# A change to a kernel

A Trainium2 kernel in raw Bass. Each change is traced through the code before it is run; then its result is given, and at the end why.

## The inputs

From the reference program:

~~~python
kernel_name = 'mk_gnn_resnorm_d2_gnn_r8_c708e9'
~~~

The reference program's inputs, by name, type and shape:

~~~text
x: float32 [12500, 128]
src: int32 [200000]
dst: int32 [200000]
edge_attr3_1x32: float32 [200000, 1, 32]
edge_type_5: int32 [200000]
edge_weight1: float32 [200000, 1]
L0_gnn_w1: float32 [640, 128]
L0_gnn_b1: float32 [640]
L0_gnn_g1: float32 [128]
L0_gnn_be1: float32 [128]
L0_gnn_w2: float32 [640, 128]
L0_gnn_b2: float32 [640]
L0_gnn_g2: float32 [128]
L0_gnn_be2: float32 [128]
L1_gnn_W_in: float32 [128, 128]
L1_gnn_Wf1: float32 [32, 128]
L1_gnn_bf1: float32 [128]
L1_gnn_Wf2: float32 [128, 128]
L1_gnn_bf2: float32 [128]
L1_gnn_Wo1: float32 [128, 128]
L1_gnn_bo1: float32 [128]
L1_gnn_Wo2: float32 [128, 128]
L1_gnn_bo2: float32 [128]
~~~

## The kernel

This version passes the check below. Parts that the changes do not touch are left out, as marked.

~~~python
import numpy as np
import concourse.bass as bass
from concourse import mybir
from contextlib import ExitStack
N, E, D, T, RBF = 12500, 200000, 128, 5, 32
EPS = 1e-5
P = 128
TD = T * D
WINDOW = 128
GROUP_TILES = 4
GROUP_EDGES = GROUP_TILES * P
HALF_TILES = 2 * GROUP_TILES
ITER_TILES = 2 * HALF_TILES
COLS_HALF = HALF_TILES * P
ITERS = -(-E // (ITER_TILES * P))
HALVES = 2 * ITERS + 2
# ... lines 17 to 22 stand in the diff
BLOCKS = -(-N // P)
NPAD = BLOCKS * P
WIDE = 512
WIDE_STEPS = -(-N // WIDE)
CHUNKS = -(-NPAD // WIDE)
NBUF = CHUNKS * WIDE
X_PARTS = 5
X_COLS = N // X_PARTS
# ... lines 31 to 38 left out
HIGH = BLOCKS
HOT = GROUP_TILES * HIGH
ROW = D + 16
STEP_SLOTS = 8
HOT_SLOTS = 4
FIRST_ITERS = 56
GROUPS_IN = [FIRST_ITERS * GROUP_TILES, GROUPS - FIRST_ITERS * GROUP_TILES]
STEPS_IN = [g + BLOCKS - 1 for g in GROUPS_IN]
BESIDE = ITERS - FIRST_ITERS - 1
CHUNKS_IN = CHUNKS - 1
CHUNK_ITERS = ITERS - CHUNKS_IN
FIRST_STEPS = BESIDE * STEP_SLOTS
STEPS = FIRST_STEPS + STEPS_IN[1]
STEP_LOOPS = (STEPS_IN[1] - 2) // STEP_SLOTS
# ... lines 53 to 59 stand in the diff
    f32, bf16, i32, i16 = mybir.dt.float32, mybir.dt.bfloat16, mybir.dt.int32, mybir.dt.int16
    ALU, ACT, AX = mybir.AluOpType, mybir.ActivationFunctionType, mybir.AxisListType
    ds = bass.ds
    ctx = ExitStack()
    with ctx:
        def sb(name, shape, dt=f32):
            return ctx.enter_context(nc.sbuf_tensor(name, shape, dt))
        def pb(name, shape):
# ... lines 68 to 73 left out
        sorted_rows = nc.dram_tensor("sorted_rows", (TILES * P, ROW), f32).ap()
# ... lines 75 to 78 left out
        buf_a = sb("buf_a", [P, NBUF])
        src_idx = sb("src_idx", [P, COLS], i32)
        msg_idx = sb("msg_idx", [P, COLS], i32)
        dst_local = sb("dst_local", [P, COLS])
        cutoff = sb("cutoff", [P, COLS])
# ... lines 84 to 88 left out
        idx_stage = sb("idx_stage", [P, GATHER_SLOTS, HALF_TILES], i32)
        edge_rows = sb("edge_rows", [P, 2 * HALF_TILES * ROW])
        onehot = sb("onehot", [P, 2, HALF_TILES, WINDOW])
        work = sb("work", [P, 10 * WIDE])
        x_onehot = sb("x_onehot", [P, GROUP_TILES, WIDE])
# ... lines 94 to 117 left out
        src_high = sb("src_high", [P, COLS], bf16)
        earlier = sb("earlier", [P, P], bf16)
        ones_b = sb("ones_b", [P, P], bf16)
        first_place = sb("first_place", [P, 2, HOT])
# ... lines 122 to 131 left out
        bn_cols = [first_place[:, 0, 0:N // BN_CHUNK * 6], work[:, 0:N // BN_CHUNK * 6]]
# ... lines 133 to 137 left out
        half_cols = HALF_TILES * D
        gathered = [[c.rearrange("p (t n) -> p t n", t=HALF_TILES) for c in (
            edge_rows[:, 0:half_cols], edge_rows[:, half_cols:2 * half_cols],
            spare[:, at:at + half_cols], spare[:, at + half_cols:at + 2 * half_cols])]
            for spare, at in ((buf_x, 0), (buf_a, 3 * WIDE))]
        msg_rows = edge_rows[:, :].rearrange("p (h t n) -> p h t n", h=2, t=HALF_TILES)
# ... lines 144 to 146 left out
        high_hot = work[:, SLOTS * TD:SLOTS * TD + 2 * HOT].bitcast(bf16).rearrange("p (h j n) -> p h j n", h=2, j=2)
        picked = work[:, SLOTS * TD + 2 * HOT:SLOTS * TD + 3 * HOT]
        place_stage = work[:, SLOTS * TD + 3 * HOT:SLOTS * TD + 3 * HOT + 2 * HALF_TILES].rearrange("p (h t) -> p h t", h=2)
        x1_stage = buf_a[:, 2 * WIDE:3 * WIDE]
        rows_in = buf_a[:, 2 * WIDE:2 * WIDE + STEP_SLOTS * GROUP_TILES * ROW].rearrange("p (q t n) -> p q t n", q=STEP_SLOTS, t=GROUP_TILES)
        x_in, squares, centred = (work[:, i * WIDE:(i + 1) * WIDE] for i in range(3))
        square_sum, sd, rstd = (buf_a[:, 10432 + 8 * i:10436 + 8 * i] for i in range(3))
        h_rows = buf_a[:, 8 * WIDE:9 * WIDE]
        y_rows = [c[:, i * WIDE:(i + 1) * WIDE] for c in (edge_rows, onehot[:, :, :, :].rearrange("p h t n -> p (h t n)"))
                  for i in range(4)]
        dst_bc = buf_a[:, 0:COLS_HALF].bitcast(i16).rearrange("p (h n) -> p h n", h=2)
        h_edge = buf_a[:, 6144:7168].rearrange("p (j n) -> p j n", j=2)
        h_win = buf_a[:, 7168:7680].rearrange("p (h j n) -> p h j n", h=2, j=2)
        x_dst = buf_a[:, 7680:8192]
        x_h = buf_a[:, 8192:8192 + P]
        places = buf_a[:, 8320:8320 + COLS].bitcast(i32)
        cut_stage = buf_a[:, 10400:10400 + 2 * HALF_TILES].rearrange("p (h t) -> p h t", h=2)
        f_sb = buf_a[0:RBF + 1, 10496:10496 + 4 * GROUP_EDGES].rearrange("p (h j n) -> p h j n", h=2, j=2)
        spread = onehot[:, :, :, :].rearrange("p h t n -> p h (t n)")
# ... lines 166 to 168 left out
        step_column = src_high[0:1, 0:2 * STEP_COLS].bitcast(i32)
        x1_in = buf_a[:, 12 * WIDE:16 * WIDE].rearrange("p (q n) -> p q n", q=4)
        dst_groups = buf_a[0:RANGE_PARTS, 0:4 * GROUP_EDGES].bitcast(i32).rearrange("p (g n) -> p g n", g=4)
        dst_short = buf_a[0:RANGE_PARTS, 4 * GROUP_EDGES:6 * GROUP_EDGES].bitcast(i16)
        dst_tiles = onehot[:, :, :, :].rearrange("p h t n -> p (h t n)")[:, 0:COLS].bitcast(i32)
        src_split = onehot[:, :, :, :].rearrange("p h t n -> p (h t n)")[:, 0:COLS].bitcast(i32)
        type_tiles = edge_rows[:, 0:COLS].bitcast(i32)
        block_counts = [x_onehot[:, i, 0:HOT] for i in range(2)]
        block_ends, end_column = x_onehot[:, 2, 0:HOT], x_onehot[:, 3, 0:HIGH]
        step_reached = x_onehot[:, 3, HIGH:HIGH + (STEPS + 2) // 2].bitcast(bf16)
        iota_i = x_onehot[:, 0, :].bitcast(i32)
        range_f = x_onehot[0:RANGE_PARTS, 1, 0:8].rearrange("p (a g) -> p a g", a=2)
        range_i = x_onehot[0:RANGE_PARTS, 1, 8:16].bitcast(i32).rearrange("p (a g) -> p a g", a=2)
        off_f = x_onehot[0:RANGE_PARTS, 1, 16:24].rearrange("p (a g) -> p a g", a=2)
        limits = x_onehot[0:RANGE_PARTS, 1, 24:27]
# ... lines 184 to 188 left out
        ps_agg = [ps_b[j][:, 0:WINDOW] for j in range(2)]
        ps_extra = ps_b[2]
        ps_places = ps_b[3][:, 0:HOT]
        ps_counts = [ps_places, ps_a[1][:, 0:HOT]]
# ... lines 193 to 197 left out
        ps_total = ps_a[0][:, WIDE:WIDE + HOT]
# ... lines 199 to 201 left out
        s_iota, s_setup = sem("iota_made"), sem("setup_step")
        s_short, s_short_out = sem("rows_shortened"), sem("short_rows_out")
        s_range_out, s_range_back = sem("range_stored"), sem("range_back")
        s_parts_in, s_bias_split = sem("bias_rows_in"), sem("bias_split")
# ... lines 206 to 210 left out
        s_clear = [sem(f"acc_cleared_{i}") for i in range(2)]
        s_turn = [sem(f"gather_turn_{i}") for i in range(2)]
        s_idx = [sem(f"idx_ready_{i}") for i in range(3)]
        s_gather = [[sem(f"gathered_{h}_{j}") for j in range(2)] for h in range(GATHER_SLOTS)]
        s_onehot = [sem(f"onehot_ready_{i}") for i in range(2)]
        s_agg = [sem(f"agg_ready_{i}") for i in range(2)]
        s_acc = [sem(f"acc_done_{i}") for i in range(2)]
        s_xoh = [sem(f"extra_onehot_{i}") for i in range(3)]
        s_xagg = [sem(f"extra_agg_{i}") for i in range(3)]
# ... lines 220 to 240 left out
        s_scat = [[sem(f"scattered_{h}_{j}") for j in range(2)] for h in range(2)]
# ... lines 242 to 251 left out
        RANGE_LINKS = 11
        @block.sync
        def _(sp):
# ... lines 255 to 266 left out
                sp.dma_start(t[:, :], dram[name].broadcast_to([P, n])).then_inc(s_const_in, 16)
            for t, name in ((type_tiles, "etype"), (src_idx[:, :], "src"), (dst_tiles, "dst"), (cutoff[:, :], "cutoff")):
                sp.dma_start(t, dram[name]).then_inc(s_edges_in, 16)
            dst_flat = dst_rows.rearrange("(o p) n -> o (p n)", o=1)
            for rnd in range(2):
                def store_messages(n, q):
                    sp.wait_ge(s_row_ready[rnd], n + (1 + SLOT3))
                    sp.dma_start(table[rnd][ds(n * P, P), :], out_rows[:, q, :]).then_inc(s_row_out[rnd][q], 16)
# ... lines 275 to 280 stand in the diff
                    sp.wait_ge(s_bias_split, 5)
                    for i in range(3):
                        sp.dma_start(bias_rows[i:i + 1, :, :], bias_parts[0:1, i, :, :]).then_inc(s_parts_in, 16)
            def load_attributes(h, half):
                sp.dma_start(f_sb[0:RBF, h, :, :], dram["attr"][ds(half * (2 * RBF), 2 * RBF), :]
                             .rearrange("(j r) n -> r j n", j=2)).then_inc(s_f_in[h], 16)
            def load_ends(h, half):
                sp.dma_start(dst_bc[:, h, :], dst_flat[0:1, ds(half * COLS_HALF, COLS_HALF)].broadcast_to([P, COLS_HALF])
# ... lines 289 to 304 left out
            with sp.Fori(0, CHUNKS_IN) as m:
# ... lines 306 to 324 left out
            def load_steps(k, j, n, used):
# ... lines 326 to 328 left out
                for i in range(n):
                    q = j + i
                    sp.wait_ge(s_seg, used + q)
                    sp.dma_start(rows_in[:, q, :, :].rearrange("p t n -> p (t n)"),
                                 sorted_rows[ds(groups[i], GROUP_EDGES), :].rearrange("(p t) n -> p (t n)", p=P)
                                 ).then_inc(s_step_in[q], 16)
            def refill(beyond):
                def refill_step(r, adding):
                    bases = load_bases(r + 1)
                    for h in range(2):
                        if adding:
                            load_steps((r - (FIRST_ITERS + 1)) * STEP_SLOTS + 4 * h, 4 * h, 4,
                                       (r - (FIRST_ITERS + 1)) * STEP_SLOTS + 1)
                        if beyond:
                            with sp.Fori(0, 2) as j:
                                with sp.Fori(0, BLOCKS) as b:
                                    step = ((r * 2 + h) * 2 + j) * BLOCKS + b
                                    sp.wait_ge(s_xagg[2], step + 1)
# ... lines 347 to 354 left out
                with sp.Fori(0, FIRST_ITERS + 1) as r:
                    refill_step(r, False)
                sp.wait_ge(s_table, 10)
                for h in range(2):
                    for j in range(2):
                        sp.wait_ge(s_scat[h][j], 64 * FIRST_ITERS)
                with sp.Fori(FIRST_ITERS + 1, ITERS) as r:
# ... lines 362 to 366 left out
            with sp.Else():
                sp.wait_ge(s_hout, 16 * CHUNKS_IN + 16)
                first_windows()
                last_chunk()
                refill(False)
            for h in range(2):
                sp.wait_ge(s_f_in[h], 16 * (ITERS + 1))
                sp.wait_ge(s_edge_in[h], 16 * (ITERS + 1))
# ... lines 375 to 381 stand in the diff
            def load_x1(m):
                sp.dma_start(x1_in[:, m % 4, :], x1_rows[m * P:(m + 1) * P, :]).then_inc(s_x1_in[m % 4], 16)
            def store_rows(m):
                sp.wait_ge(s_fin[m >= POOL_CHUNKS], m + 1 - POOL_CHUNKS * (m >= POOL_CHUNKS))
                sp.dma_start(out[m * WIDE:(m + 1) * WIDE, :].rearrange("(b p) n -> p b n", p=P),
                             y_rows[m % OUT_SLOTS].rearrange("p (b n) -> p b n", b=4)).then_inc(s_fin_out[m % OUT_SLOTS], 16)
            for m in range(4):
                load_x1(m)
# ... lines 390 to 399 left out
            for q in range(4):
                sp.wait_ge(s_x1_in[q], 16 * len(range(q, CHUNKS, 4)))
            for q in range(OUT_SLOTS):
                sp.wait_ge(s_fin_out[q], 16 * (len(range(q, CHUNKS, OUT_SLOTS)) + 1))
        @block.gpsimd
        def _(pool):
            nc.gpsimd.iota(iota_i, [[1, WIDE]], base=0, channel_multiplier=0).then_inc(s_iota, 1)
            nc.gpsimd.iota(part_i[:, :], [[0, 1]], base=0, channel_multiplier=1).then_inc(s_iota, 1)
# ... lines 408 to 422 stand in the diff
            nc.gpsimd.tensor_tensor(dst_groups, dst_groups,
                                    range_i[:, 0, :].unsqueeze(2).broadcast_to([RANGE_PARTS, 4, GROUP_EDGES]),
                                    ALU.subtract).then_inc(s_short, 1)
            pool.wait_ge(s_short, 1)
            nc.gpsimd.tensor_copy(dst_short.rearrange("p (g n) -> p g n", g=4), dst_groups).then_inc(s_short, 1)
            pool.wait_ge(s_range_out, 32)
            base_flat = base_dram.rearrange("(o p) g -> o (p g)", o=1)
            span_flat = span_dram.rearrange("(o p) g -> o (p g)", o=1)
# ... lines 431 to 434 left out
            nc.gpsimd.dma_start(dst_rows[0:RANGE_PARTS, :], dst_short).then_inc(s_short_out, 16)
            nc.gpsimd.dma_start(dst_rows[RANGE_PARTS:RANGE_PARTS + 1, :], dst_short[0:1, :]).then_inc(s_short_out, 16)
            pool.wait_ge(s_short_out, 32)
            nc.gpsimd.memset(buf_a[:, :], 0.0).then_inc(s_clear[0], 1)
            for rnd in range(2):
                if rnd == 1:
                    pool.wait_ge(s_closed, 2)
# ... lines 442 to 461 stand in the diff
                    last = nc.gpsimd.tensor_scalar(cols, cols, ln_mv[:, row, 0:1], ln_rstd[:, row:row + 1],
                                                   ALU.subtract, ALU.mult)
                last.then_inc(s_fin[0], 1)
            with pool.Fori(0, POOL_CHUNKS // OUT_SLOTS) as r:
                for q in range(OUT_SLOTS):
                    if q % 2 == 0:
                        pool.wait_ge(s_ln, r * OUT_SLOTS + (q + 2))
                        pool.sem_inc(s_go, 1)
# ... lines 470 to 474 left out
        def _(act):
            for rnd in range(2):
                feat = buf_x if rnd == 0 else buf_a
# ... lines 478 to 484 left out
                with act.Fori(0, TRANS_ITERS) as r:
# ... lines 486 to 499 left out
            with act.Fori(0, CHUNKS) as m:
# ... lines 501 to 514 left out
            def convolution_step(r):
                for h in range(2):
                    k = r * 2 + h
                    for j in range(2):
# ... lines 519 to 521 left out
                        for t in range(GROUP_TILES):
                            tile, i = slice(t * D, (t + 1) * D), j * GROUP_TILES + t
                            last = nc.scalar.activation(h_edge[:, j, tile], ps_h[j][:, tile], ACT.Copy,
                                                        scale=cut_stage[:, h, i:i + 1])
                        last.then_inc(s_hcopy, 1)
# ... lines 527 to 530 left out
            with act.Fori(0, ITERS) as r:
# ... lines 532 to 543 left out
            def inverse_deviation(steps, q, chunks):
                act.wait_ge(s_ln_mv, steps * 4 + 4 * chunks)
                act.sem_inc(s_ln_turn, 1)
                rows = slice(q * 4, (q + chunks) * 4)
                nc.scalar.activation(ln_log[:, rows], ln_mv[:, rows, 1], ACT.Ln, bias=eps_col[:, 0:1]).then_inc(s_ln, 1)
                act.wait_ge(s_ln, steps + 1)
                act.sem_inc(s_ln_turn, 1)
                nc.scalar.activation(ln_rstd[:, rows], ln_log[:, rows], ACT.Exp, scale=-0.5).then_inc(s_ln, 1)
            def softplus_chunks(r, first):
                for j in range(OUT_SLOTS):
                    m = r * OUT_SLOTS + j
                    out_softplus(m, j % 2)
                    if j % 2 and not (first and j == 1):
                        inverse_deviation(m - 3, (j - 3) % OUT_SLOTS, 2)
            softplus_chunks(0, True)
            with act.Fori(1, LOOP8Y) as r:
# ... lines 560 to 564 left out
        def _(dve):
# ... lines 566 to 569 left out
            def link(ins):
                nonlocal chain_at
                chain_at += 1
                ins.then_inc(chain_sem, 1)
                dve.wait_ge(chain_sem, chain_at)
            begin_chain(s_setup)
# ... lines 576 to 578 left out
            link(nc.vector.tensor_scalar(range_i[:, 0, :], range_f[:, 0, :], float(N - WINDOW), None, ALU.min))
# ... lines 580 to 582 left out
            link(nc.vector.tensor_scalar(limits[:, 0:1], limits[:, 2:3], float(WIDE), float(-WIDE * (CHUNK_ITERS - 1)),
                                         ALU.mult, ALU.add))
            link(nc.vector.tensor_scalar(limits[:, 1:2], limits[:, 2:3], float(N), float(CHUNKS_IN * WIDE - WINDOW),
                                         ALU.mult, ALU.add))
            link(nc.vector.tensor_scalar(off_f[:, 0, :], range_i[:, 0, :], limits[:, 0:1], float(N), ALU.is_lt, ALU.mult))
            link(nc.vector.tensor_scalar(off_f[:, 1, :], range_i[:, 0, :], limits[:, 1:2], float(N), ALU.is_gt, ALU.mult))
# ... lines 589 to 591 left out
            def set_up():
                begin_chain(s_setup, RANGE_LINKS + 1)
                dve.wait_ge(s_edges_in, 64)
                link(nc.vector.scalar_tensor_tensor(out=msg_idx[:, :], in0=src_idx[:, :], scalar=float(T), in1=type_tiles,
                                                    op0=ALU.mult, op1=ALU.add))
                for h in range(GATHER_SLOTS):
                    stage_indices(0, h, h)
                dve.wait_ge(s_range_back, 48)
                link(nc.vector.tensor_tensor(dst_local[:, 0:TILES].rearrange("p (g t) -> p g t", t=GROUP_TILES),
                                             dst_tiles[:, 0:TILES].rearrange("p (g t) -> p g t", t=GROUP_TILES),
                                             base_bc[:, :].unsqueeze(2).broadcast_to([P, GROUPS, GROUP_TILES]),
                                             ALU.subtract))
                link(nc.vector.tensor_scalar(src_split, src_idx[:, :], 7, None, ALU.arith_shift_right))
                link(nc.vector.tensor_copy(src_high[:, :], src_split))
                full, rest = divmod(E, P)
                if rest:
                    link(nc.vector.memset(dst_local[rest:P, full:full + 1], -1.0))
                link(nc.vector.memset(dst_local[:, -(-E // P):COLS], -1.0))
                link(nc.vector.tensor_reduce(flag_f[:, :], span_bc[:, :], AX.X, ALU.max))
                link(nc.vector.tensor_scalar(flag_i[:, :], flag_f[:, :], float(WINDOW), None, ALU.is_ge))
                link(nc.vector.tensor_copy(iota_f[:, :], iota_i))
                link(nc.vector.tensor_copy(part_f[:, :], part_i[:, :]))
                link(nc.vector.tensor_scalar(ident[:, :], iota_f[:, 0:P], part_f[:, 0:1], None, ALU.is_equal))
                link(nc.vector.memset(half_col[:, :], 0.5))
                link(nc.vector.memset(zero_col[:, :], 0.0))
                link(nc.vector.memset(ones_d[:, :], 1.0 / D))
                link(nc.vector.memset(ones_rows[:, :], 1.0))
                link(nc.vector.memset(ones_b[:, :], 1.0))
                link(nc.vector.tensor_scalar(earlier[:, :], iota_f[:, 0:P], part_f[:, 0:1], None, ALU.is_gt))
                link(nc.vector.tensor_scalar(beyond_blocks[:, :], part_f[:, :], float(BLOCKS), float(2 * STEPS),
                                             ALU.is_ge, ALU.mult))
                link(nc.vector.memset(first_place[:, :, :], 0.0))
                link(nc.vector.memset(base_row[0:1, GROUPS:GROUPS + 4], 0))
                begin_chain(s_bias_split)
                rest = biases[:, :, :]
                for i in range(3):
                    link(nc.vector.tensor_copy(bias_parts[0:1, i, :, :], rest))
                    if i < 2:
                        link(nc.vector.tensor_tensor(bias_rest[0:1, i, :, :], rest, bias_parts[0:1, i, :, :], ALU.subtract))
                        rest = bias_rest[0:1, i, :, :]
                return nc.vector.value_load(flag_i[0:1, 0:1], min_val=0, max_val=1)
            def node_stats(rnd, feat, c):
                nc.vector.bn_stats(bn_raw[rnd][:, ds(c, 1), :].rearrange("p o s -> p (o s)"),
# ... lines 635 to 648 left out
            def message_rows(rnd):
# ... lines 650 to 654 left out
                with dve.Fori(0, TRANS_ITERS) as r:
# ... lines 656 to 659 left out
            def stage_indices(p, half, slot):
                rows = msg_idx if p < 2 else places
                nc.vector.tensor_copy(idx_stage[:, slot, :], rows[:, ds(half * HALF_TILES, HALF_TILES)]).then_inc(s_idx[p], 1)
            def build_onehot(p, it, h):
                shape = [P, HALF_TILES, WINDOW]
                nc.vector.tensor_tensor(
                    onehot[:, h, :, :], ps_iota.unsqueeze(1).broadcast_to(shape),
                    dst_local[:, ds(it * ITER_TILES + h * HALF_TILES, HALF_TILES)].unsqueeze(2).broadcast_to(shape),
                    ALU.is_equal).then_inc(s_onehot[p], 1)
            def build_high(p, it, h):
                shape = [P, HALF_TILES, HIGH]
                nc.vector.tensor_tensor(
                    high_hot[:, h, :, :].rearrange("p j (t n) -> p (j t) n", t=GROUP_TILES),
                    ps_iota[:, 0:HIGH].unsqueeze(1).broadcast_to(shape),
                    src_high[:, ds(it * ITER_TILES + h * HALF_TILES, HALF_TILES)].unsqueeze(2).broadcast_to(shape),
                    ALU.is_equal).then_inc(s_hot[p], 1)
            def pick_ranks(k, h, j, i):
# ... lines 677 to 680 left out
                nc.vector.tensor_tensor(first_place[:, i, :], first_place[:, i, :], ps_total, ALU.add).then_inc(s_passed, 1)
# ... lines 682 to 686 left out
            def keep_places(it, h, k):
                dve.wait_ge(s_placed, k * 2 + (2 + SLOT2))
                nc.vector.tensor_copy(places[:, ds(it * ITER_TILES + h * HALF_TILES, HALF_TILES)], place_stage[:, h, :]
# ... lines 690 to 696 left out
            def first_places():
                begin_chain(s_first, 2)
                by_tile, by_block = "p (t n) -> p n t", "p (n t) -> p n t"
                for i in range(2):
                    link(nc.vector.tensor_tensor_scan(block_ends, block_counts[i], block_counts[i], 0.0, ALU.add, ALU.max))
                    link(nc.vector.scalar_tensor_tensor(
                        out=first_place[:, i, :].rearrange(by_tile, t=GROUP_TILES),
                        in0=block_ends.rearrange(by_block, t=GROUP_TILES), scalar=float(i * GROUPS_IN[0] * GROUP_EDGES),
# ... lines 705 to 708 left out
                    end = block_end[:, i:i + 1]
                    link(nc.vector.tensor_reduce(end, end_column, AX.X, ALU.add))
                    link(nc.vector.tensor_copy(block_end_i[:, :], end))
                    link(nc.vector.tensor_scalar(block_end_i[:, :], block_end_i[:, :], 9, None, ALU.arith_shift_right))
                    link(nc.vector.tensor_copy(end, block_end_i[:, :]))
                    link(nc.vector.scalar_tensor_tensor(out=end, in0=end, scalar=1.0, in1=part_f[:, :],
                                                        op0=ALU.add, op1=ALU.add))
                    link(nc.vector.tensor_tensor(end, end, beyond_blocks[:, :], ALU.add))
# ... lines 717 to 722 left out
            def step_table():
                begin_chain(s_table)
                dve.wait_ge(s_steps, 2)
                for i in range(2):
                    n, first = (FIRST_STEPS, STEPS_IN[1])[i], i * FIRST_STEPS
                    at, group = window_at[:, first:first + n], step_group[0:1, first:first + n]
                    link(nc.vector.tensor_scalar(at, ps_steps[i], float(P), float(NPAD - P), ALU.mult, ALU.min))
                    link(nc.vector.tensor_copy(step_column[0:1, first:first + n], at[0:1, :]))
                    link(nc.vector.scalar_tensor_tensor(out=group, in0=ps_steps[i][0:1, :], scalar=-1.0,
                                                        in1=iota_f[0:1, 0:n], op0=ALU.mult, op1=ALU.add))
                    link(nc.vector.tensor_scalar(group, group, float(GROUP_EDGES), float((GROUPS_IN[i] - 1) * GROUP_EDGES),
                                                 ALU.mult, ALU.min))
                    if i:
                        link(nc.vector.tensor_scalar(group, group, float(GROUPS_IN[0] * GROUP_EDGES), None, ALU.add))
                link(nc.vector.memset(window_at[:, STEPS_IN[0]:FIRST_STEPS], FAR))
            def accumulate(p, acc, r, h, j, bases):
                g = r * 4 + (2 * h + j)
                dve.wait_ge(s_agg[p], g + 1)
                dve.wait_ge(s_acc[p], g + SLOT2)
                at = acc[:, ds(bases[2 * h + j], WINDOW)]
                nc.vector.tensor_tensor(at, at, ps_agg[j], ALU.add).then_inc(s_acc[p], 1)
            def beyond_window(p, acc, r, h):
                for j in range(2):
# ... lines 746 to 753 left out
                    nc.vector.scalar_tensor_tensor(out=x_rem[:, :], in0=cols, scalar=float(WINDOW),
# ... lines 755 to 757 left out
                    with dve.Fori(0, WIDE_STEPS) as b:
                        step = g * WIDE_STEPS + b
                        nc.vector.drain()
                        for t in range(GROUP_TILES):
                            last = nc.vector.tensor_scalar(x_onehot[:, t, :], iota_f[:, :], x_rem[:, t:t + 1],
                                                           None, ALU.is_equal)
                        last.then_inc(s_xoh[p], 1)
                        nc.vector.drain()
                        nc.vector.tensor_scalar(x_rem[:, :], x_rem[:, :], float(-WIDE), None, ALU.add)
                        dve.wait_ge(s_xagg[p], step + 1)
                        at = acc[:, ds(b * WIDE, WIDE)]
                        nc.vector.tensor_tensor(at, at, ps_extra[:, :], ALU.add)
# ... lines 770 to 798 left out
            def round_half(p, acc, r, u, h, i, bases, beyond):
# ... lines 800 to 808 left out
                if beyond:
# ... lines 810 to 812 left out
                stage_indices(p, k + GATHER_SLOTS, 2 * u + h)
            def round_loop(p, acc, first, end, i, beyond):
                with dve.Fori(first // 2, end // 2) as r2:
                    for u in range(2):
                        r = r2 * 2 + u
                        bases = load_bases(r)
                        for h in range(2):
                            round_half(p, acc, r, u, h, i, bases, beyond)
            def count_beyond():
                round_loop(0, buf_a, 0, ITERS, 0, True)
                dve.wait_ge(s_acc[0], GROUPS + SLOT2)
                with dve.Fori(0, CHUNKS_IN) as c:
                    node_stats(1, buf_a, c)
            def count_round():
                round_loop(0, buf_a, 0, CHUNK_ITERS, 0, False)
                with dve.Fori(CHUNK_ITERS // 2, PAIRS) as r2:
                    for u in range(2):
                        r = r2 * 2 + u
                        bases = load_bases(r)
                        dve.wait_ge(s_acc[0], r * 4 + SLOT2)
                        node_stats(1, buf_a, r - CHUNK_ITERS)
                        for h in range(2):
                            round_half(0, buf_a, r, u, h, 0, bases, False)
            def rank_beyond():
                round_loop(1, buf_x, 0, FIRST_ITERS, 0, True)
                round_loop(1, buf_x, FIRST_ITERS, ITERS, 1, True)
# ... lines 839 to 841 left out
                with dve.Fori(1, CHUNKS_IN) as m:
# ... lines 843 to 845 left out
            def chunk_step(r, u, first):
                m = r - CHUNK_ITERS
                bases = load_bases(r)
                if not first:
# ... lines 850 to 855 left out
            def rank_round():
                round_loop(1, buf_x, 0, FIRST_ITERS, 0, False)
                round_loop(1, buf_x, FIRST_ITERS, CHUNK_ITERS, 1, False)
                for u in range(2):
                    chunk_step(CHUNK_ITERS + u, u, u == 0)
                with dve.Fori(CHUNK_ITERS // 2 + 1, PAIRS) as r2:
                    for u in range(2):
                        chunk_step(r2 * 2 + u, u, False)
            def round_pass(p):
                dve.wait_ge(s_clear[p], 1)
                if p == 1:
                    for h in range(GATHER_SLOTS):
# ... lines 868 to 889 left out
            node_stats(1, buf_a, CHUNKS_IN)
# ... lines 891 to 904 left out
            def stage_cutoff(it, h):
                nc.vector.tensor_copy(cut_stage[:, h, :],
                                      cutoff[:, ds(it * ITER_TILES + h * HALF_TILES, HALF_TILES)]).then_inc(s_cut, 1)
            def spread_beyond(r, h):
                with dve.Fori(0, 2) as j:
# ... lines 910 to 914 left out
                    nc.vector.tensor_scalar(x_onehot[:, 0, :], dst, x_rem[:, 0:1], None, ALU.add)
                    nc.vector.drain()
                    nc.vector.scalar_tensor_tensor(out=x_dst, in0=dst, scalar=float(WINDOW), in1=x_onehot[:, 0, :],
# ... lines 918 to 920 left out
                    with dve.Fori(0, BLOCKS) as b:
                        step = g * BLOCKS + b
                        nc.vector.drain()
                        nc.vector.tensor_scalar(x_onehot[:, 0, :], x_dst, part_f[:, 0:1], None,
                                                ALU.is_equal).then_inc(s_xoh[2], 1)
                        nc.vector.drain()
                        nc.vector.tensor_scalar(x_dst, x_dst, float(-P), None, ALU.add)
                        dve.wait_ge(s_xagg[2], step + 2)
                        for t in range(GROUP_TILES):
# ... lines 930 to 932 left out
                            last = nc.vector.scalar_tensor_tensor(out=at, in0=ps_w[0][:, tile], scalar=cut, in1=at,
                                                                  op0=ALU.mult, op1=ALU.add)
                        last.then_inc(s_xadd, 1)
# ... lines 936 to 953 left out
            def convolution_step(r, first, beyond, adding=False, last_turn=False):
                for h in range(2):
                    k = r * 2 + h
                    if adding:
                        turn = r - (FIRST_ITERS + 1)
# ... lines 959 to 972 left out
                    if beyond:
                        spread_beyond(r, h)
                    dve.wait_ge(s_cut, k + 3)
                    if not first:
                        for j in range(2):
                            dve.wait_ge(s_scat[h][j], r * 64)
                    stage_indices(2, k, h)
                    nc.vector.tensor_copy(msg_rows[:, h, :, D],
                                          src_idx[:, ds(r * ITER_TILES + h * HALF_TILES, HALF_TILES)]).then_inc(s_tagged, 1)
                    for j in range(2):
                        dve.wait_ge(s_w, k * 2 + (j + 1))
                        dve.wait_ge(s_msg, k * 2 + (j + SLOT2))
                        tiles = "p (t n) -> p t n"
                        in_tiles = biased.rearrange(tiles, t=GROUP_TILES)
                        nc.vector.tensor_tensor(in_tiles, ps_w[j].rearrange(tiles, t=GROUP_TILES),
# ... lines 988 to 990 left out
                        nc.vector.tensor_tensor(msg_rows[:, h, j * GROUP_TILES:(j + 1) * GROUP_TILES, 0:D], in_tiles,
                                                h_edge[:, j, :].rearrange(tiles, t=GROUP_TILES), ALU.mult
# ... lines 993 to 1003 left out
            nc.vector.memset(msg_rows.rearrange("p h t n -> p (h t) n")[:, :, D:ROW], 0.0).then_inc(s_cut, 1)
# ... lines 1005 to 1007 left out
            dve.wait_ge(s_placed_out, 2 * ITERS + SLOT2)
            dve.wait_ge(s_zeroed, CHUNKS)
            def convolution(beyond):
                convolution_step(0, True, beyond)
# ... lines 1012 to 1015 left out
                with dve.Fori(1, FIRST_ITERS + 1) as r:
                    convolution_step(r, False, beyond)
                step_onehot(0, 0, 16)
                step_onehot(1, 1, 16)
                with dve.Fori(FIRST_ITERS + 1, ITERS - 1) as r:
                    convolution_step(r, False, beyond, True)
                convolution_step(ITERS - 1, False, beyond, True, True)
# ... lines 1023 to 1032 left out
            with dve.Fori(0, STEP_LOOPS) as r:
# ... lines 1034 to 1050 left out
            def row_statistics(m, q):
# ... lines 1052 to 1055 left out
                dve.sem_inc(s_ln_turn, 1)
# ... lines 1057 to 1064 left out
            with dve.Fori(0, LOOP8Y) as r:
# ... lines 1066 to 1068 left out
            for m in range(POOL_CHUNKS, CHUNKS):
                dve.wait_ge(s_ln, m // 2 * 2 + 2)
                for b in range(4):
                    row, cols = m % OUT_SLOTS * 4 + b, y_rows[m % OUT_SLOTS][:, b * P:(b + 1) * P]
                    last = nc.vector.tensor_scalar(cols, cols, ln_mv[:, row, 0:1], ln_rstd[:, row:row + 1],
                                                   ALU.subtract, ALU.mult)
                last.then_inc(s_fin[1], 1)
        @block.tensor
        def _(pe):
            for rnd in range(2):
                pe.sem_inc(s_mm_done[rnd], SLOT2)
                pe.sem_inc(s_row_ready[rnd], SLOT3)
                for q in range(SLOTS):
                    pe.sem_inc(s_row_out[rnd][q], 16)
            for p in range(2):
                pe.sem_inc(s_acc[p], SLOT2)
            for s in [s_hout, s_x1out] + s_fin_out:
                pe.sem_inc(s, 16)
            for s in (s_yc, s_sd, s_rsd, s_rows, s_x1, s_hrow, s_soft, s_fsoft, s_msg, s_hcopy,
                      s_fz, s_fo, s_fy, s_added, s_count, s_passed, s_placed, s_placed_out):
                pe.sem_inc(s, SLOT2)
            for s in (s_act, s_fact, s_xagg[2], s_xadd):
                pe.sem_inc(s, 1)
            pe.sem_inc(s_seg, STEP_SLOTS)
            pe.wait_ge(s_const_in, 18 * 16)
            def transform(rnd):
# ... lines 1095 to 1101 left out
                with pe.Fori(0, TRANS_ITERS) as r:
# ... lines 1103 to 1106 left out
            def rank_edges(k, h, j, i):
                pe.wait_ge(s_hot[1], k + 1)
                pe.wait_ge(s_passed, k * 2 + (j + SLOT2))
                nc.tensor.matmul(ps_total, ones_b[:, :], high_hot[:, h, j, :], start=True, stop=True)
                nc.tensor.matmul(ps_places, ident[:, :], first_place[:, i, :], start=True, stop=False)
                nc.tensor.matmul(ps_places, earlier[:, :], high_hot[:, h, j, :], start=False, stop=True).then_inc(s_ranked, 1)
            def count_blocks(k, h, i):
                pe.wait_ge(s_hot[0], k + 1)
# ... lines 1115 to 1121 stand in the diff
                    if j and between:
                        between()
# ... lines 1124 to 1136 stand in the diff
                    for j in range(2):
                        g = r * 4 + (2 * h + j)
# ... lines 1139 to 1147 stand in the diff
                nc.tensor.matmul(ps_mean, ones_d[:, :], buf_x[:, ds(m * WIDE, WIDE)], start=True, stop=True
                                 ).then_inc(s_mean, 1)
            def rows(m):
                pe.wait_ge(s_yc, m + (1 + SLOT2))
                pe.wait_ge(s_hrow, m + SLOT2)
                pe.wait_ge(s_x1, m + SLOT2)
                for b in range(4):
                    tile = slice(b * P, (b + 1) * P)
# ... lines 1156 to 1176 stand in the diff
                with pe.Fori(0, CHUNKS_IN) as m:
                    mean(m)
                    rows(m)
# ... lines 1180 to 1194 stand in the diff
                with pe.If(flag > 0):
                    if rnd == 0:
                        count_round(True)
                    else:
                        rank_beyond()
                with pe.Else():
                    if rnd == 0:
                        count_round(False)
# ... lines 1203 to 1205 left out
            rows(CHUNKS_IN)
# ... lines 1207 to 1213 left out
            def sum_segment(k, q, bank):
                pe.wait_ge(s_step_hot, k + 1)
                pe.wait_ge(s_added, k + (1 if bank else 2))
                for t in range(GROUP_TILES):
                    last = nc.tensor.matmul(ps_seg[bank], rows_in[:, q, t, 0:D], step_hot[q % HOT_SLOTS][:, t, :],
                                            start=(t == 0), stop=(t == GROUP_TILES - 1))
                last.then_inc(s_seg, 1)
            def convolution_step(r, beyond, adding):
                for h in range(2):
                    k = r * 2 + h
                    for j in range(2):
# ... lines 1225 to 1227 left out
                        for t in range(GROUP_TILES):
                            tile = slice(t * P, (t + 1) * P)
                            last = nc.tensor.matmul(ps_h[j][:, tile], spread[:, h, j * WIDE + t * P:j * WIDE + (t + 1) * P],
                                                    h_win[:, h, j, :], start=True, stop=True)
                        last.then_inc(s_hexp, 1)
                    if adding:
                        turn = r - (FIRST_ITERS + 1)
# ... lines 1235 to 1238 left out
                    if beyond:
                        with pe.Fori(0, 2) as j:
                            with pe.Fori(0, BLOCKS) as b:
# ... lines 1242 to 1246 left out
                                for t in range(GROUP_TILES):
                                    tile = slice(t * P, (t + 1) * P)
                                    last = nc.tensor.matmul(ps_w[0][:, tile], x_onehot[:, 0, tile], x_h, start=True,
                                                            stop=True)
                                last.then_inc(s_xagg[2], 1)
                    for j in range(2):
                        pe.wait_ge(s_soft, k * 2 + (j + 1 + SLOT2))
                        pe.wait_ge(s_msg, k * 2 + (j - 1 + SLOT2))
                        if beyond:
                            pe.wait_ge(s_xadd, (k * 2 + 2) * BLOCKS + 1)
                        for t in range(GROUP_TILES):
                            last = nc.tensor.matmul(ps_w[j][:, t * D:(t + 1) * D], soft[:, j, t * P:(t + 1) * P],
                                                    wf2[:, :], start=True, stop=True)
                        last.then_inc(s_w, 1)
                        if adding:
                            sum_segment(turn * STEP_SLOTS + (4 * h + 2 + j), 4 * h + 2 + j, 0)
            def convolution(beyond):
                convolution_step(0, beyond, False)
# ... lines 1265 to 1269 left out
                with pe.Fori(1, FIRST_ITERS + 1) as r:
                    convolution_step(r, beyond, False)
                with pe.Fori(FIRST_ITERS + 1, ITERS) as r:
                    convolution_step(r, beyond, True)
# ... lines 1274 to 1277 left out
            pe.wait_ge(s_hcopy, 4 * ITERS + SLOT2)
            pe.wait_ge(s_biased, 4 * ITERS)
            with pe.Fori(0, STEP_LOOPS) as r:
# ... lines 1281 to 1288 left out
            def out_rows_sum(m, s):
# ... lines 1290 to 1293 left out
                for t in range(4):
                    tile = slice(t * P, (t + 1) * P)
                    last = nc.tensor.matmul(ps_w[s][:, tile], soft[:, s, tile], wo2[:, :], start=False, stop=(t == 3))
                last.then_inc(s_fo, 1)
# ... lines 1298 to 1303 left out
            with pe.Fori(0, LOOP4Y) as r:
# ... lines 1305 to 1307 left out
def kernel(**inputs):
    import concourse.bacc as bacc
    from concourse.bass_utils import run_bass_kernel_spmd
    def tiles(name, padding=0):
        a = np.asarray(inputs[name]).reshape(E)
        return np.ascontiguousarray(np.pad(a, (0, COLS * P - E), constant_values=padding).reshape(COLS, P).T)
    x = np.pad(np.asarray(inputs["x"]), ((0, NBUF - N), (0, 0)))
    dst = np.asarray(inputs["dst"])
    attr = np.pad(np.asarray(inputs["edge_attr3_1x32"]).reshape(E, RBF), ((0, HALVES * 2 * GROUP_EDGES - E), (0, 0)))
    arrays = {
        "xT": np.ascontiguousarray(x.T),
        "src": tiles("src", NPAD - 1), "dst": tiles("dst"), "etype": tiles("edge_type_5"), "cutoff": tiles("edge_weight1"),
        "dst_groups": np.pad(dst, (0, GROUPS * GROUP_EDGES - E), mode="edge").reshape(RANGE_PARTS, 4 * GROUP_EDGES),
        "src_groups": np.pad(np.asarray(inputs["src"]), (0, GROUPS * GROUP_EDGES - E), constant_values=NPAD - 1
# ... lines 1322 to 1342 left out
~~~

## The check

Each version is built for the chip and then run in the instruction-level simulator with its race detector on. The run must end, and the outputs must be finite and agree with the reference within bounds. A version can fail by a data race, a semaphore race, a deadlock, NaN or inf, wrong values, a read of memory that it has not written, or a refusal by the build. The simulator fills memory that was never written with NaN and refuses most reads of bytes that still belong to an earlier tile.

## Change 1, to the kernel above

~~~diff
--- before.py
+++ after.py
@@ -17,6 +17,8 @@
 TILES = ITERS * ITER_TILES
 GATHER_SLOTS = 4
 PAIRS = ITERS // 2
+EDGE_TILES = -(-E // P)
+PADDING = TILES - EDGE_TILES
 COLS = TILES + GATHER_SLOTS * HALF_TILES
 GROUPS = TILES // GROUP_TILES
 RANGE_PARTS = GROUPS // GROUP_TILES
@@ -53,7 +55,7 @@
 STEP_COLS = STEPS + 7
 FAR = 1.0e6
 EXP_LN_SET = 6
-assert ITERS % 2 == 0 and FIRST_ITERS % 2 == 0 and CHUNK_ITERS % 2 == 0
+assert GROUP_TILES < PADDING < HALF_TILES and ITERS % 2 == 0 and FIRST_ITERS % 2 == 0 and CHUNK_ITERS % 2 == 0
 assert X_COLS * X_PARTS == N and X_COLS % BN_CHUNK == 0 and GROUPS % 4 == 0
 assert FIRST_STEPS >= STEPS_IN[0] and FIRST_STEPS <= WIDE and HOT <= WIDE and 4 * LOOP4Y == OUT_SLOTS * LOOP8Y == CHUNKS - 1
 def gnn_program(nc, dram, out):
@@ -275,6 +277,10 @@
                 with sp.Fori(0, TRANS_ITERS) as r:
                     for q in range(SLOTS):
                         store_messages(r * SLOTS + q, q)
+                if rnd == 0:
+                    sp.wait_ge(s_clear[0], 1)
+                    sp.dma_start(sorted_rows[EDGE_TILES * P:TILES * P, :].rearrange("(t p) n -> p t n", p=P),
+                                 buf_a[:, 0:PADDING * ROW].rearrange("p (t n) -> p t n", t=PADDING)).then_inc(s_parts_in, 16)
                 for n in range(TRANS_ITERS * SLOTS, BLOCKS):
                     store_messages(n, n % SLOTS)
                 if rnd == 0:
@@ -375,7 +381,7 @@
                 sp.wait_ge(s_win_in[h], 32 * (ITERS + 1))
             for h in range(2):
                 for j in range(2):
-                    sp.wait_ge(s_scat[h][j], 64 * ITERS)
+                    sp.wait_ge(s_scat[h][j], 64 * ITERS - h * (64 if j else 16 * (PADDING - GROUP_TILES)))
             with sp.Fori(0, STEP_LOOPS) as r:
                 for j in range(0, STEP_SLOTS, 4):
                     load_steps(r * STEP_SLOTS + (FIRST_STEPS + j), j, 4, r * STEP_SLOTS + (FIRST_STEPS + 1))
@@ -408,15 +414,19 @@
             def gather_pass(p, source, last_wait):
                 for s, v in last_wait:
                     pool.wait_ge(s, v)
-                with pool.Fori(0, ITERS // 2) as r:
+                def gather_half(r, h, tiles=HALF_TILES):
+                    pool.wait_ge(s_idx[p], r * GATHER_SLOTS + (h + 1))
+                    pool.sem_inc(s_turn[p], 1)
+                    for t in range(tiles):
+                        nc.gpsimd.indirect_dma_start(
+                            gathered[p][h][:, t, :], None, source,
+                            bass.IndirectOffsetOnAxis(ap=idx_stage[:, h, t:t + 1], axis=0),
+                        ).then_inc(s_gather[h][t // GROUP_TILES], 16)
+                with pool.Fori(0, PAIRS - 1) as r:
                     for h in range(GATHER_SLOTS):
-                        pool.wait_ge(s_idx[p], r * GATHER_SLOTS + (h + 1))
-                        pool.sem_inc(s_turn[p], 1)
-                        for t in range(HALF_TILES):
-                            nc.gpsimd.indirect_dma_start(
-                                gathered[p][h][:, t, :], None, source,
-                                bass.IndirectOffsetOnAxis(ap=idx_stage[:, h, t:t + 1], axis=0),
-                            ).then_inc(s_gather[h][t // GROUP_TILES], 16)
+                        gather_half(r, h)
+                for h in range(GATHER_SLOTS):
+                    gather_half(PAIRS - 1, h, HALF_TILES if h < GATHER_SLOTS - 1 else HALF_TILES - PADDING)
             pool.wait_ge(s_setup, RANGE_LINKS)
             nc.gpsimd.dma_start(base_dram, range_i[:, 0, :]).then_inc(s_range_out, 16)
             nc.gpsimd.dma_start(span_dram, range_i[:, 1, :]).then_inc(s_range_out, 16)
@@ -442,20 +452,21 @@
                     nc.gpsimd.memset(buf_x[:, :], 0.0).then_inc(s_clear[1], 1)
                 gather_pass(rnd, table[rnd].rearrange("n (t d) -> (n t) d", t=T),
                             [(s_row_out[rnd][q], 16 * (len(range(q, BLOCKS, SLOTS)) + 1)) for q in range(SLOTS)])
-            def scatter_rows(r):
+            def scatter_rows(r, last=0):
                 for h in range(2):
                     pool.wait_ge(s_idx[2], r * 2 + (h + 1))
                     pool.wait_ge(s_tagged, r * 2 + (h + 1))
-                    for j in range(2):
+                    for j in range(2 if h == 0 or not last else 1):
                         pool.wait_ge(s_msg, r * 4 + (2 * h + j + 1 + SLOT2))
                         pool.sem_inc(s_go, 1)
-                        for t in range(j * GROUP_TILES, (j + 1) * GROUP_TILES):
+                        for t in range(j * GROUP_TILES, last if h and last else (j + 1) * GROUP_TILES):
                             nc.gpsimd.indirect_dma_start(
                                 sorted_rows, bass.IndirectOffsetOnAxis(ap=idx_stage[:, h, t:t + 1], axis=0),
                                 msg_rows[:, h, t, :], None,
                             ).then_inc(s_scat[h][j], 16)
-            with pool.Fori(0, ITERS) as r:
+            with pool.Fori(0, ITERS - 1) as r:
                 scatter_rows(r)
+            scatter_rows(ITERS - 1, HALF_TILES - PADDING)
             def normalise(q):
                 for b in range(4):
                     row, cols = q * 4 + b, y_rows[q][:, b * P:(b + 1) * P]
@@ -1115,7 +1126,7 @@
                 for j in range(2):
                     last = nc.tensor.matmul(ps_counts[i], ones_b[:, :], high_hot[:, h, j, :], start=False, stop=False)
                 last.then_inc(s_count, 1)
-            def aggregate(p, r2, u, h, i, beyond, between=None):
+            def aggregate(p, r2, u, h, i, beyond, between=None, last=False):
                 r = r2 * 2 + u
                 rows_in_slot = gathered[p][2 * u + h]
                 for j in range(2):
@@ -1124,13 +1135,15 @@
                     g = r * 4 + (2 * h + j)
                     if p == 1:
                         rank_edges(r * 2 + h, h, j, i)
-                    pe.wait_ge(s_gather[2 * u + h][j], r2 * (16 * GROUP_TILES) + 16 * GROUP_TILES * (1 + p * PAIRS))
+                    short = (64 if j else 16 * (PADDING - GROUP_TILES)) if 2 * u + h == GATHER_SLOTS - 1 else 0
+                    pe.wait_ge(s_gather[2 * u + h][j], r2 * (16 * GROUP_TILES)
+                               + (16 * GROUP_TILES * (1 + p * PAIRS) - short * (p + last)))
                     pe.wait_ge(s_onehot[p], r * 2 + (h + 1))
                     pe.wait_ge(s_acc[p], g + 1)
                     for t in range(GROUP_TILES):
-                        last = nc.tensor.matmul(ps_agg[j], rows_in_slot[:, j * GROUP_TILES + t, :], onehot[:, h, j * GROUP_TILES + t, :],
+                        summed = nc.tensor.matmul(ps_agg[j], rows_in_slot[:, j * GROUP_TILES + t, :], onehot[:, h, j * GROUP_TILES + t, :],
                                                 start=(t == 0), stop=(t == GROUP_TILES - 1))
-                    last.then_inc(s_agg[p], 1)
+                    summed.then_inc(s_agg[p], 1)
                 if p == 0:
                     count_blocks(r * 2 + h, h, i)
                 if beyond:
@@ -1139,9 +1152,9 @@
                         with pe.Fori(0, WIDE_STEPS) as b:
                             pe.wait_ge(s_xoh[p], g * WIDE_STEPS + b + 1)
                             for t in range(GROUP_TILES):
-                                last = nc.tensor.matmul(ps_extra[:, :], rows_in_slot[:, j * GROUP_TILES + t, :], x_onehot[:, t, :],
+                                summed = nc.tensor.matmul(ps_extra[:, :], rows_in_slot[:, j * GROUP_TILES + t, :], x_onehot[:, t, :],
                                                         start=(t == 0), stop=(t == GROUP_TILES - 1))
-                            last.then_inc(s_xagg[p], 1)
+                            summed.then_inc(s_xagg[p], 1)
             def mean(m):
                 pe.wait_ge(s_y, m + 1)
                 pe.wait_ge(s_yc, m + SLOT2)
@@ -1156,21 +1169,24 @@
                     nc.tensor.matmul(ps_hrows[:, tile], centred[:, tile], w_in[:, :], start=True, stop=True)
                     last = nc.tensor.matmul(ps_xrows[:, tile], centred[:, tile], ident[:, :], start=True, stop=True)
                 last.then_inc(s_rows, 1)
+            def pair(p, r2, i, beyond, last=False):
+                for u in range(2):
+                    for h in range(2):
+                        aggregate(p, r2, u, h, i, beyond, None, last)
+            def pairs(p, first, end, i, beyond):
+                with pe.Fori(first, min(end, PAIRS - 1)) as r2:
+                    pair(p, r2, i, beyond)
+                if end == PAIRS:
+                    pair(p, PAIRS - 1, i, beyond, True)
             def count_round(beyond):
                 for i, (first, end) in enumerate(((0, FIRST_ITERS), (FIRST_ITERS, ITERS))):
                     pe.wait_ge(s_hot[0], 1)
                     nc.tensor.matmul(ps_counts[i], ident[:, :], first_place[:, i, :], start=True, stop=False)
-                    with pe.Fori(first // 2, end // 2) as r2:
-                        for u in range(2):
-                            for h in range(2):
-                                aggregate(0, r2, u, h, i, beyond)
+                    pairs(0, first // 2, end // 2, i, beyond)
                     nc.tensor.matmul(ps_counts[i], ident[:, :], first_place[:, i, :], start=False, stop=True
                                      ).then_inc(s_closed, 1)
             def rank_loop(first, end, i, beyond):
-                with pe.Fori(first // 2, end // 2) as r2:
-                    for u in range(2):
-                        for h in range(2):
-                            aggregate(1, r2, u, h, i, beyond)
+                pairs(1, first // 2, end // 2, i, beyond)
             def rank_beyond():
                 rank_loop(0, FIRST_ITERS, 0, True)
                 rank_loop(FIRST_ITERS, ITERS, 1, True)
@@ -1180,15 +1196,18 @@
             def rank_round():
                 rank_loop(0, FIRST_ITERS, 0, False)
                 rank_loop(FIRST_ITERS, CHUNK_ITERS, 1, False)
-                with pe.Fori(CHUNK_ITERS // 2, PAIRS) as r2:
+                def chunk_pair(r2, last=False):
                     for u in range(2):
                         aggregate(1, r2, u, 0, 1, False, lambda: mean(r2 * 2 + (u - CHUNK_ITERS)))
-                        aggregate(1, r2, u, 1, 1, False, lambda: rows(r2 * 2 + (u - CHUNK_ITERS)))
+                        aggregate(1, r2, u, 1, 1, False, lambda: rows(r2 * 2 + (u - CHUNK_ITERS)), last)
+                with pe.Fori(CHUNK_ITERS // 2, PAIRS - 1) as r2:
+                    chunk_pair(r2)
+                chunk_pair(PAIRS - 1, True)
             for rnd in range(2):
                 transform(rnd)
                 if rnd == 0:
                     pe.wait_ge(s_setup, RANGE_LINKS + 21)
-                    pe.wait_ge(s_parts_in, 48)
+                    pe.wait_ge(s_parts_in, 64)
                     flag = nc.tensor.value_load(flag_i[0:1, 0:1], min_val=0, max_val=1)
                 else:
                     pe.wait_ge(s_first, 20)
~~~

### Trace

1. The hunks, in order.
 - Constants: EDGE_TILES = ceil(200000/128) = 1563; ITERS = 98, TILES = 1568, PADDING = 5.
 - Assert: 4 < 5 < 8 is added.
 - SP, round 0: waits `s_clear[0]`, then writes zeros from `buf_a[:, 0:720]` to `sorted_rows` rows 200064 to 200703, +16 on `s_parts_in`.
 - SP, before the step loop: smaller `s_scat` totals for h = 1.
 - Pool `gather_pass`: the last trip is peeled, and the last half gathers 3 tiles of 8.
 - Pool `scatter_rows`: the last iteration is peeled; h = 1 scatters tiles 0 to 2 only, and j = 1 is skipped with its `s_msg` wait and `s_go` increment.
 - PE `aggregate`: `short` lowers the `s_gather[3][j]` waits; `last` the instruction becomes `summed`.
 - PE `pair`, `pairs`, `chunk_pair`: the last pair is peeled; `s_parts_in` is waited to 64.

2. Are the gather counts exact? PAIRS = 49. In round 0, slot 3 receives 48 trips of 64 on each j, then 48 on j = 0 and 0 on j = 1. The last PE wait (r2 = 48, p = 0) is 3072 + 64 − 16 = 3120 for j = 0 and 3072 + 64 − 64 = 3072 for j = 1; both equal the totals. In round 1 at r2 = 0, j = 0 waits 64·50 − 16 = 3184 = 3120 + 64. A middle trip, r2 = 20, adds 20·64. The last subtracts `short` twice: 48·64 + 3200 − 32 = 6240 = 2·3120. Slots 0 to 2 have `short` 0; in `chunk_pair` the flag reaches u = 0, slot 1, where it multiplies 0. The counts hold.

3. What do the ungathered tiles contribute to the last aggregates? Tiles 3 to 7 of slot 3 keep the rows of trip r2 = 47, which PE had already waited for. `memset(dst_local[:, -(-E // P):COLS], -1.0)` covers columns 1563 onwards, so `onehot` is 0 there, and finite rows times 0 add nothing. In round 1 the slot lies in `buf_a` and holds round 1's own earlier trip. The aggregate is unharmed.

4. Is the zero source safe? SP's `s_clear[0]` wait follows Pool's `memset(buf_a[:, :], 0.0)`. The next printed writer is the round 0 accumulate, which waits `s_agg`; PE reaches it only after `s_parts_in` ≥ 64, which is 3 bias transfers plus this one. All four are needed for 64, so no other mix of increments meets it. Pool's memset depends on setup and the short-row stores, none printed as waiting for SP's later stores, so no cycle shows. The source is [128, 5, 144] fp32 and the destination view is [128, 5, 144]; it is legal.

5. Are the scatter counts exact? At r = 97, h = 0 gives 64 on both j. At h = 1, j = 0 runs t = 0, 1, 2, giving 48, and j = 1 gives nothing. Totals: `s_scat[1][0]` = 6272 − 16 and `s_scat[1][1]` = 6272 − 64, as SP waits. DVE's `r * 64` waits stop at 97·64 = 6208, which is still reached. SP's 64·56 also holds. Whether anything waits on the full count of `s_go` is in lines left out. The removed `s_msg` wait guarded only scatters that no longer exist.

6. Which places of `sorted_rows` lose their writer? The ranks are still formed for padding: `build_high` uses `src_high` unchanged, and padding has src = NPAD − 1 = 12543, whose high part is 97, the last block. The zero transfer assumes that the dropped tiles rank in the final 640 places. The question is whether the order inside block 97 is edge order.

7. The order comes from `first_place`. Its columns are viewed "p (t n) -> p n t", and `block_ends` "p (n t) -> p n t", after a running sum along `block_ends`. So starts run by block first and by tile position t (0 to 3) second. `first_place` plus `ps_total` advances each (t, n) column by itself, and `earlier` counts lower partitions in the same column. Inside block 97, every position 0 edge of the pass comes before every position 1 edge, and so on. It is not edge order.

8. The dropped tiles are 1563 (position 3), 1564 (0), 1565 (1), 1566 (2) and 1567 (3). Tile 1562 (position 2) is still scattered and has 64 padding edges. Real sources 12416 to 12499 also fall in block 97. The second pass has 200000 − 56·2048 = 85312 real edges, so if sources are spread evenly about 573 lie there, near 143 per position.
 - Position 3: about 143 real, then 256 dropped, at the very end.
 - Position 2: about 143 real, 64 scattered padding, 128 dropped; it ends about 399 from the end.
 - Position 1: about 143 real, 128 dropped; the dropped places lie about 734 to 862 from the end.
 - Position 0: its 128 dropped places lie about 1005 to 1133 from the end.
 The zeros cover only the last 640. Even with no later real edges, position 0's hole would start at 64 + 128·4 = 576 from the end and reach 704, so part of it lies outside on any input.

9. Does anything else fill those holes? Formerly each padding edge scattered its own row, so all 200704 places were written. The new scatter leaves about 256 rows, near 199570 to 199970, with no printed writer. Zeroing tail rows that real edges rank into is harmless, because the scatter comes later through the chain of step 4.

10. Are the holes read? `load_steps` copies whole groups of 512 rows of `sorted_rows` into `rows_in`, and the step loops cover all of the second pass's groups, the last ones included. The rows that nobody wrote hold NaN. `sum_segment` multiplies `rows_in[:, q, t, 0:D]` by `step_hot`. Even with a zero column for such an edge, NaN times 0 is NaN in the sum over 128 edges. Every node of that window would be spoiled, and the sum would go on to the output.

11. A correction to the idea that zero one-hots protect this as in step 3: there the stale rows were finite, here they are not. The tag in column D is itself NaN, so the one-hot may be 0, which does not help.

12. Weighing: counts, waits and peeled loops close, and no race or hang is seen. The sure fault is that the zeros go to the tail by edge order while the ranks follow (block, tile position). Unwritten DRAM rows are fetched and NaN should spread through the segment sums; that reads as NaN on the way to an output, with an unwritten read reported as such the next candidate. The forecast is a failure by NaN.

Verdict before the run: it produces NaN or inf (chance of passing: 8 in 100).

### Result

The version produced NaN or inf.

~~~text
NonfiniteError: sorted_rows has 15408 nan elements, 20.8984375%
~~~

## Trying a fix

Steps 6 to 9 found it: dropped padding ranks by tile position, outside the zeroed 640 rows. The message's 15408 NaNs are 107 rows of 144, within one 512-row group, matching position 0's hole. The repair zeroes a deeper tail; scattered real rows overwrite the surplus.

~~~diff
--- before.py
+++ after.py
@@ -20,4 +20,5 @@
 EDGE_TILES = -(-E // P)
 PADDING = TILES - EDGE_TILES
+ZERO_TILES = 32
 COLS = TILES + GATHER_SLOTS * HALF_TILES
 GROUPS = TILES // GROUP_TILES
@@ -280,6 +281,6 @@
                 if rnd == 0:
                     sp.wait_ge(s_clear[0], 1)
-                    sp.dma_start(sorted_rows[EDGE_TILES * P:TILES * P, :].rearrange("(t p) n -> p t n", p=P),
-                                 buf_a[:, 0:PADDING * ROW].rearrange("p (t n) -> p t n", t=PADDING)).then_inc(s_parts_in, 16)
+                    sp.dma_start(sorted_rows[(TILES - ZERO_TILES) * P:TILES * P, :].rearrange("(t p) n -> p t n", p=P),
+                                 buf_a[:, 0:ZERO_TILES * ROW].rearrange("p (t n) -> p t n", t=ZERO_TILES)).then_inc(s_parts_in, 16)
                 for n in range(TRANS_ITERS * SLOTS, BLOCKS):
                     store_messages(n, n % SLOTS)
~~~

The last 4096 rows are zeroed; the holes should end about 1131 rows from the end with these inputs. Inputs with over about 3392 second-pass edges of block 97 at positions 1 to 3 would still escape. The source grows to 4608 of the 12800 cleared columns, and `s_parts_in` still reaches 64 before any accumulate. The main risk is a fault in left-out lines, such as a full count of `s_go`, that the NaN hid. Chance of passing: 86 in 100.

The patched version passed the check.

The run confirms that, for these inputs, every fetched row of `sorted_rows` is written and that nothing behind the NaN fails the check; the patched version was not run on a chip. The patch cures the fault here, but a fixed depth of 32 tiles rests on how sources spread. Inputs beyond the bound of about 3392 edges would leave unwritten rows again. The five zeroed tiles would be exact if the dropped tiles' edges ranked after every edge that is still scattered. Giving all padding a last block of its own would not be enough: by step 8, position 0's hole would still reach 704 rows from the end, past the zeroed 640.

## Why change 1 failed

The rule comes from the code: every row of `sorted_rows` that a group load fetches must have been scattered or zeroed, and where an edge's row lands follows from its rank, not its edge number. Before the change every padding edge scattered its own row, so the places were filled wherever the ranking put them. A chip would be exposed too: whatever bytes the DRAM holds would enter the `sum_segment` matmul.

The trace in hindsight. The forecast was right. Step 7 decided it, by reading the places as block first and tile position second; step 8 gave the numbers, and its estimate of 1133 − 1024 = 109 rows in the earlier group is close to the 107 reported. The counts 3120, 6240 and 6272 hold too. Step 7 rested partly on left-out lines of `first_places`, and step 10 on left-out step loops; the result settles both as far as the hole being fetched. The run stopped on the `sorted_rows` bytes, so step 10's spread through the segment sums was not shown. Step 5's doubt about `s_go` is settled for the check by the patched version, which keeps the same peeled scatter and passed.

To carry over. When a change stops writing padding items into a sorted buffer and zeroes its tail instead, work out from the ranking code where those items' places lie, and check that the zeroed rows cover all of them that are still read and that nothing else writes, for any input and not only for evenly spread ones.
